# A change to a kernel

A Trainium2 kernel in Tile. Each change is traced through the code before it is run; then its result is given, and at the end why.

## The reference

~~~python
import numpy as np
import jax
import jax.numpy as jnp
def _softmax(x, axis=-1):
    return jax.nn.softmax(x, axis=axis)
def _gelu(x):
    return jax.nn.gelu(x, approximate=True)
def _silu(x):
    return jax.nn.silu(x)
def _sigmoid(x):
    return jax.nn.sigmoid(x)
def _layernorm(x, axis=-1, eps=1e-5):
    m = jnp.mean(x, axis=axis, keepdims=True)
    v = jnp.var(x, axis=axis, keepdims=True)
    return (x - m) / jnp.sqrt(v + eps)
def _scatter_add(tgt, idx, src, axis=0):
    return tgt.at[idx].add(src)
def _segment_sum(src, seg, n):
    return jax.ops.segment_sum(src, seg, n)
kernel_name = 'mk_adj_resnorm_d2_adj_512_afa544'
def setup_inputs(seed: int = 0):
    np.random.seed(seed)
    _w = jnp.asarray
    def _rec_inputs():
        import jax
        import jax.numpy as jnp
        _gk = jax.random.key(seed)
        x = -0.0002928 + 1 * jax.random.normal(jax.random.fold_in(_gk, 1), (64, 256, 512), jnp.float32)
        _a = jax.random.bernoulli(jax.random.fold_in(_gk, 2), 0.125, (256, 256))
        _af = _a.astype(jnp.float32)
        adj = _af
        return x, adj
    x, adj = _rec_inputs()
    def _L0_gnn_setup():
        import jax, jax.numpy as jnp
        import numpy as np
        B, N, D, H = (4, 2048, 512, 8)
        HD = D // H
        key = jax.random.key(seed)
        ks = jax.random.split(key, 10)
        x = jax.random.normal(ks[0], (B, N, D), dtype=jnp.float32)
        adj = (jax.random.uniform(ks[1], (N, N)) < 0.1).astype(jnp.float32)
        s = 1.0 / np.sqrt(D)
        Wq = jax.random.normal(ks[2], (D, D), dtype=jnp.float32) * s
        Wk = jax.random.normal(ks[3], (D, D), dtype=jnp.float32) * s
        Wv = jax.random.normal(ks[4], (D, D), dtype=jnp.float32) * s
        Wo = jax.random.normal(ks[5], (D, D), dtype=jnp.float32) * s
        bq = jnp.zeros((D,), jnp.float32)
        bk = jnp.zeros((D,), jnp.float32)
        bv = jnp.zeros((D,), jnp.float32)
        bo = jnp.zeros((D,), jnp.float32)
        return {'x': x, 'adj': adj, 'Wq': Wq, 'bq': bq, 'Wk': Wk, 'bk': bk, 'Wv': Wv, 'bv': bv, 'Wo': Wo, 'bo': bo}
    _L0_gnn_all = _L0_gnn_setup()
    _L0_gnn_in = {k: v for k, v in _L0_gnn_all.items() if k in ('Wq', 'bq', 'Wk', 'bk', 'Wv', 'bv', 'Wo', 'bo', )}
    del _L0_gnn_all
    def _L1_gnn_setup():
        import jax, jax.numpy as jnp
        import numpy as np
        B, N, D, O = (8, 4096, 512, 512)
        key = jax.random.key(seed)
        k1, k2, k3, k4 = jax.random.split(key, 4)
        x = jax.random.normal(k1, (B, N, D), dtype=jnp.float32)
        adj = jax.random.uniform(k2, (N, N), dtype=jnp.float32)
        weight = jax.random.normal(k3, (D, O), dtype=jnp.float32) * 0.02
        bias = jax.random.normal(k4, (O,), dtype=jnp.float32) * 0.02
        return {'x': x, 'adj': adj, 'weight': weight, 'bias': bias}
    _L1_gnn_all = _L1_gnn_setup()
    _L1_gnn_in = {k: v for k, v in _L1_gnn_all.items() if k in ('weight', 'bias', )}
    del _L1_gnn_all
    return {
        "x": x,
        "adj": adj,
        "L0_gnn_Wq": _L0_gnn_in["Wq"],
        "L0_gnn_bq": _L0_gnn_in["bq"],
        "L0_gnn_Wk": _L0_gnn_in["Wk"],
        "L0_gnn_bk": _L0_gnn_in["bk"],
        "L0_gnn_Wv": _L0_gnn_in["Wv"],
        "L0_gnn_bv": _L0_gnn_in["bv"],
        "L0_gnn_Wo": _L0_gnn_in["Wo"],
        "L0_gnn_bo": _L0_gnn_in["bo"],
        "L1_gnn_weight": _L1_gnn_in["weight"],
        "L1_gnn_bias": _L1_gnn_in["bias"],
    }
def reference(x, adj, L0_gnn_Wq, L0_gnn_bq, L0_gnn_Wk, L0_gnn_bk, L0_gnn_Wv, L0_gnn_bv, L0_gnn_Wo, L0_gnn_bo, L1_gnn_weight, L1_gnn_bias):
    import jax
    import jax.numpy as jnp
    def _L0_gnn_ref(x, adj, Wq, bq, Wk, bk, Wv, bv, Wo, bo):
        import jax, jax.numpy as jnp
        import numpy as np
        B, N, D, H = (4, 2048, 512, 8)
        HD = D // H
        b, n, d = x.shape
        q = (x @ Wq + bq).reshape(b, n, H, HD)
        k = (x @ Wk + bk).reshape(b, n, H, HD)
        v = (x @ Wv + bv).reshape(b, n, H, HD)
        scores = jnp.einsum('bqhd,bkhd->bhqk', q, k) / jnp.sqrt(jnp.float32(HD))
        scores = scores + (1.0 - adj)[None, None, :, :] * -1000000000.0
        attn = jax.nn.softmax(scores, axis=-1)
        out = jnp.einsum('bhqk,bkhd->bqhd', attn, v).reshape(b, n, d)
        return out @ Wo + bo
    def _L1_gnn_ref(x, adj, weight, bias):
        import jax, jax.numpy as jnp
        import numpy as np
        B, N, D, O = (8, 4096, 512, 512)
        y = jnp.einsum('nm,bmd->bnd', adj, x)
        out = jnp.einsum('bnd,do->bno', y, weight) + bias
        return out
    x = _layernorm(x + _L0_gnn_ref(x, adj, L0_gnn_Wq, L0_gnn_bq, L0_gnn_Wk, L0_gnn_bk, L0_gnn_Wv, L0_gnn_bv, L0_gnn_Wo, L0_gnn_bo), axis=-1)
    x = _layernorm(x + _L1_gnn_ref(x, adj, L1_gnn_weight, L1_gnn_bias), axis=-1)
    return x
~~~

## The kernel

This version passes the check below.

~~~python
import math
from contextlib import ExitStack
import concourse.bass as bass
import concourse.tile as tile
from concourse import mybir
from concourse.masks import make_identity
F32 = mybir.dt.float32
F32R = mybir.dt.float32r
I32 = mybir.dt.int32
AF = mybir.ActivationFunctionType
OP = mybir.AluOpType
AX = mybir.AxisListType
P = 128
H = 8
EPS = 1e-5
FINE = 4096.0
RHO = 4095 / 4096
CUT = 4096 / 4095 * (1 - 2.0 ** -13)
MASKED = -1000000000.0
RANGE = 1e15
def tile_adj_resnorm(tc, x, adj, wq, bq, wk, bk, wv, bv, wo, bo, w1, b1, out):
    good = fast(tc, x, adj, wq, bq, wk, bk, wv, bv, wo, bo, w1, b1, out)
    with tc.If(good < P):
        general(tc, x, adj, wq, bq, wk, bk, wv, bv, wo, bo, w1, b1, out)
def fast(tc, x, adj, wq, bq, wk, bk, wv, bv, wo, bo, w1, b1, out):
    nc = tc.nc
    B, N, D = x.shape
    HD = D // H
    DC = D // P
    NC = N // P
    NP = B // 2
    HF = D // 2
    assert B % 2 == 0 and B > 4 and D == 512 and N == 256 and HD == 64
    qscale = 1.0 / math.sqrt(HD)
    xc = x.rearrange("(t b) (c p) d -> t b c p d", b=2, p=P)
    xb = x.rearrange("(t b) (m i) (d q j) -> t d q i (b m) j", b=2, i=32, d=DC, q=4)
    xr = x.rearrange("(t b) (c p) d -> t p b c d", b=2, p=P)
    outr = out.rearrange("(t b) (c p) d -> t b p c d", b=2, p=P)
    ctx = ExitStack()
    pool = lambda name, bufs, **kw: ctx.enter_context(tc.tile_pool(name=name, bufs=bufs, **kw))
    cpool = pool("consts", 1)
    one = pool("one", 1)
    two = pool("two", 2)
    four = pool("four", 4)
    wring = pool("wr", 6)
    scratch = pool("scratch", 1, space=bass.MemoryType.DRAM)
    small = pool("small", 2)
    ps_at = pool("ps_at", 5, space=bass.MemoryType.PSUM)
    ps_mm = pool("ps_mm", 3, space=bass.MemoryType.PSUM)
    XC, XF, XP, R, Q, K, V, E, SM, O, SET, HL, ST, LN = ({} for _ in range(14))
    RAW, SCRATCH, W = {}, {}, {}
    def load_x(p, i):
        if p < NP:
            t = XC[p, i] = four.tile([P, D], F32, name="x")
            for q in range(4):
                nc.sync.dma_start(t[q * 32:(q + 1) * 32].rearrange("i (m j) -> i m j", j=32), xb[p, i, q])
    def load_r(p):
        if p < NP:
            t = two.tile([P, 2, NC, D], F32, name="r")
            nc.sync.dma_start(t, xr[p])
            R[p] = [t[:, b] for b in range(2)]
    def by_partition(b, name):
        t = cpool.tile([P, DC], F32, name=name)
        nc.sync.dma_start(t, b.rearrange("(c p) -> p c", p=P))
        return t
    def on_all(b, name):
        t = cpool.tile([P, D], F32, name=name)
        nc.sync.dma_start(t, b.partition_broadcast(P))
        return t
    STAGES = [("v", 0), ("qk1", 0), ("qk0", 1)]
    for p in range(1, NP):
        STAGES += [("v", p), ("qk1", p), ("o", p - 1), *([("qk0", p + 1)] if p + 1 < NP else []), ("l", p - 1)]
    STAGES += [("o", NP - 1), ("l", NP - 1)]
    ended = [0]
    def ring(name):
        return [wring.tile([P, 2, 2, D], F32R, name="wr") for _ in range(3)]
    def load_w(stage):
        name, p = stage
        if stage not in W and not (p == NP - 1 and name in "ol"):
            W[stage] = ring(name)
            for i in range(3):
                nc.gpsimd.dma_start(W[stage][i], SCRATCH[name, i])
    def end_stage():
        ended[0] += 1
        if ended[0] + 1 < len(STAGES) and ended[0] > 1:
            load_w(STAGES[ended[0] + 1])
    def split(raw, parts):
        high, low, diff = parts
        nc.scalar.activation(high, raw, AF.Copy, scale=CUT)
        nc.vector.scalar_tensor_tensor(low, high.bitcast(F32), -RHO, raw, op0=OP.mult, op1=OP.add)
        nc.vector.scalar_tensor_tensor(diff, high.bitcast(F32), -1 / FINE, low.bitcast(F32), op0=OP.mult, op1=OP.add)
        nc.scalar.activation(low, low.bitcast(F32), AF.Copy, scale=FINE / RHO)
    def keep(name, i, k, part):
        if (name, i) not in SCRATCH:
            SCRATCH[name, i] = scratch.tile([P, 2, 2, D], F32, name=f"{name}{i}")
        to = SCRATCH[name, i] if k is None else SCRATCH[name, i][:, k // 2, k % 2]
        nc.sync.dma_start(to, part.bitcast(F32))
    def split_in_ring(stage, k):
        name, p = stage
        if k == 0:
            W[stage] = ring(name)
        t = [w[:, k // 2, k % 2] for w in W[stage]]
        if name == "v":
            split(RAW["v", k], t)
        else:
            g, which = int(name[2]), "qk"[k // 2]
            raw = RAW[which][:, 2 * (k % 2):2 * (k % 2) + 2, g * HF:(g + 1) * HF]
            split(raw, [u.rearrange("p (k e) -> p k e", k=2) for u in t])
        if k == DC - 1:
            for i in range(3):
                keep(name, i, None, W[stage][i])
    def split_aside(name, k):
        t = [four.tile([P, D], F32R, name="sh") for _ in range(3)]
        split(RAW[name, k], t)
        for i in range(3):
            keep(name, i, k, t[i])
    ones = cpool.tile([P, 32], F32, name="ones")
    nc.gpsimd.memset(ones, 1.0)
    rows0 = []
    for i in range(4):
        t = four.tile([P, D], F32, name="o")
        nc.sync.dma_start(t, xc[0, i // 2, i % 2])
        rows0.append(t)
    for which, w in (("q", wq), ("k", wk)):
        RAW[which] = two.tile([P, DC, D], F32, name="r")
        nc.scalar.dma_start(RAW[which][:, :, 0:HF], w.rearrange("(c p) e -> p c e", p=P)[:, :, 0:HF])
    ident = one.tile([P, P], F32, name="z")
    make_identity(nc, ident)
    nc.scalar.activation(small.tile([P, 1], F32, name="table"), ones[:, 0:1], AF.Exp)
    bq_s, bk_s = by_partition(bq, "bq"), by_partition(bk, "bk")
    for k in range(DC):
        RAW["v", k] = four.tile([P, D], F32, name="sh")
        nc.sync.dma_start(RAW["v", k], wv[k * P:(k + 1) * P])
    for which, w in (("q", wq), ("k", wk)):
        nc.scalar.dma_start(RAW[which][:, :, HF:], w.rearrange("(c p) e -> p c e", p=P)[:, :, HF:])
    adj_s = two.tile([P, NC, N], F32, name="vc")
    nc.sync.dma_start(adj_s, adj.rearrange("(c p) m -> p c m", p=P))
    for i in range(4):
        load_x(1, i)
    for k in range(DC):
        RAW["o", k] = four.tile([P, D], F32, name="sl")
        nc.sync.dma_start(RAW["o", k], wo[k // 2 * HF:(k // 2 + 1) * HF].rearrange("(h a i) e -> a h i e", h=4, a=2)[k % 2])
    bv_s = cpool.tile([P, DC], F32, name="bv")
    for d in range(DC):
        nc.sync.dma_start(bv_s[:, d:d + 1], bv.rearrange("(g h a i u) -> g a h i u", h=4, a=2, i=32, u=1)[d // 2, d % 2])
    bo_s, b1_s = on_all(bo, "bo"), on_all(b1, "b1")
    for k in range(DC):
        RAW["l", k] = four.tile([P, D], F32, name="sd")
        nc.sync.dma_start(RAW["l", k], w1[k * P:(k + 1) * P])
    power = cpool.tile([P, 2], F32, name="power")
    nc.gpsimd.memset(power, -0.5)
    adjT = cpool.tile([P, NC, N], F32R, name="adjT")
    mask = adjT.bitcast(F32)
    acc = cpool.tile([P, 2, N // 32], F32, name="acc")
    def adj_t():
        pt = ps_mm.tile([P, NC, N], F32, name="mm")
        for mc in range(NC):
            for c in range(NC):
                nc.tensor.transpose(pt[:, mc, c * P:(c + 1) * P], adj_s[:, c, mc * P:(mc + 1) * P], ident)
        nc.vector.tensor_copy(adjT, pt)
        square = two.tile([P, NC, N], F32, name="vc")
        nc.vector.tensor_tensor(square, adj_s, adj_s, op=OP.mult)
        nc.vector.tensor_tensor(square, square, adj_s, op=OP.not_equal)
        nc.vector.memset(acc, 0.0)
        nc.vector.tensor_reduce(acc[:, 0, 0:1], square, AX.XY, OP.max)
        nc.vector.tensor_scalar(acc, acc, RANGE * RANGE, None, op0=OP.mult)
    def bv_wo():
        wide = one.tile([P, DC, P], F32, name="z")
        nc.vector.tensor_copy(wide, bv_s[:, :, None].to_broadcast([P, DC, P]))
        pm = ps_mm.tile([P, D], F32, name="mm")
        for d in range(DC):
            nc.tensor.matmul(pm, wide[:, d, :], RAW["o", d], start=d == 0, stop=d == DC - 1)
        nc.vector.tensor_tensor(bo_s, bo_s, pm, op=OP.add)
    def x_first(i):
        if i == 0:
            for d in range(DC):
                if d % 2 == 0:
                    t = one.tile([P, 2, D], F32, name=f"e{2 + d // 2}")
                XF[0, d] = t[:, d % 2]
        pt = ps_mm.tile([P, DC, P], F32, name="mm")
        for d in range(DC):
            nc.tensor.transpose(pt[:, d, :], rows0[i][:, d * P:(d + 1) * P], ident)
        for d in range(DC):
            to = XF[0, d][:, i * P:(i + 1) * P]
            if d % 2:
                nc.scalar.activation(to, pt[:, d], AF.Copy)
            else:
                nc.vector.tensor_copy(to, pt[:, d])
    def x_t(p, k):
        if p < NP:
            XF[p, k] = two.tile([P, D], F32, name="xT")
            nc.vector.transpose(XF[p, k], XC.pop((p, k)))
            load_x(p + 1, k)
    def x_high(p, k):
        if p < NP:
            XP[p, k] = [four.tile([P, D], F32R, name=n) for n in ("high", "low", "diff")]
            nc.scalar.activation(XP[p, k][0], XF[p, k], AF.Copy, scale=CUT)
    def rest(parts, a):
        high, low, diff = parts
        nc.vector.scalar_tensor_tensor(low, high.bitcast(F32), -RHO, a, op0=OP.mult, op1=OP.add)
        nc.vector.scalar_tensor_tensor(diff, low.bitcast(F32), -FINE, high.bitcast(F32), op0=OP.mult, op1=OP.add)
    def x_rest(p, k):
        if p < NP:
            rest(XP[p, k], XF.pop((p, k)) if p else XF[p, k])
    def set_high(name, p, b, half, a):
        free = p == NP - 1 and (name, half) != ("o", 0) and (name, b) != ("l", 1)
        names = ("high", "low", "diff") if free else ("sh", "sl", "sd")
        t = SET[name, p, b, half] = [four.tile([P, 2, N], F32R, name=n) for n in names]
        nc.scalar.activation(t[0], a, AF.Copy, scale=CUT)
    def o_high(p, b, g):
        if 0 <= p < NP:
            set_high("o", p, b, g, O[p, b, g])
    def o_rest(p, b, g):
        if 0 <= p < NP:
            rest(SET["o", p, b, g], O.pop((p, b, g)))
    def operands(name, p, j, k):
        cols = slice(j * P, (j + 1) * P)
        if name == "v":
            pairs = [(XP[p, k][i][:, cols], W["v", p][i][:, k // 2, k % 2]) for i in range(3)]
        elif name in "qk":
            g, c = divmod(j, 2)
            if p == 0 and g == 0:
                return [(RAW[name][:, k, cols], XF[p, k])]
            e = slice(c * P, (c + 1) * P)
            w = [t[:, "qk".index(name)].rearrange("p s (k e) -> p (s k) e", k=2)[:, k, e] for t in W[f"qk{g}", p]]
            pairs = [(w[i], XP[p, k][i]) for i in range(3)]
        else:
            b, c = divmod(j, 2)
            t = SET[name, p, b, k // 2]
            pairs = [(t[i][:, k % 2, c * P:(c + 1) * P], W[name, min(p, NP - 2)][i][:, k // 2, k % 2]) for i in range(3)]
        return [pairs[i] for i in (1, 0, 2)]
    def product(name, p, j):
        pm = ps_mm.tile([P, D], F32, name="mm")
        pairs = [operands(name, p, j, k) for k in range(DC)]
        n = len(pairs[0])
        for i in range(n):
            for k in range(DC):
                nc.tensor.matmul(pm, *pairs[k][i], start=i == 0 and k == 0, stop=i == n - 1 and k == DC - 1)
        scale = RHO if n == 3 else 1.0
        b, c = divmod(j, 2)
        if name in "ol":
            r = R[p][b][:, c]
            if c == 0:
                ST[p, name, b] = two.tile([P, 2], F32, name="sums")
            nc.vector.scalar_tensor_tensor(r, pm, scale, r, op0=OP.mult, op1=OP.add, accum_out=ST[p, name, b][:, c:c + 1])
        elif name == "v":
            if c == 0:
                V[p, b] = two.tile([P, NC, D], F32, name="v")
            nc.scalar.activation(V[p, b][:, c], pm, AF.Copy, scale=scale)
        else:
            T, bias = (K, bk_s) if name == "k" else (Q, bq_s)
            if c == 0:
                T[p, b] = two.tile([P, 2, 2, N], F32, name=name + "T")
            nc.scalar.activation(T[p, b][:, c].rearrange("p b i -> p (b i)"), pm, AF.Identity, bias=bias[:, j:j + 1], scale=scale)
    def values(p, g, between=()):
        if not 0 <= p < NP:
            for f, *args in between:
                f(*args)
            return
        at = ps_at.tile([P, 2, N], F32, name="at")
        for b in range(2):
            sm = SM.pop((p, g, b))
            for h in range(4):
                nc.tensor.matmul(at[h * 32:(h + 1) * 32, b, :], ones, sm[:, h % 2, h // 2, :], start=True, stop=True)
        zc = one.tile([P, 2, N], F32, name="zc")
        nc.scalar.activation(zc, at, AF.Copy)
        for f, *args in between:
            f(*args)
        vc = []
        for b in range(2):
            at = ps_at.tile([P, 2, N], F32, name="at")
            for a in range(2):
                for kc in range(NC):
                    for h in range(4):
                        col = g * HF + h * HD + a * 32
                        nc.tensor.matmul(at[h * 32:(h + 1) * 32, a, :], V[p, b][:, kc, col:col + 32],
                                         E[p, g, b, kc][:, h % 2, h // 2, :], start=kc == 0, stop=kc == NC - 1)
            vc.append(two.tile([P, 2, N], F32, name="vc"))
            nc.scalar.activation(vc[b], at, AF.Copy)
        n = 2 * N // 32
        z = one.tile([P, 2 * N], F32, name="z")
        nc.vector.transpose(z, zc.rearrange("p b n -> p (b n)"))
        z1 = z.rearrange("p (j k) -> p j k", k=32)[:, :, 0]
        rz = small.tile([P, n], F32, name="rz")
        nc.vector.reciprocal(rz, z1)
        rs = one.tile([P, 2, N], F32, name="zc")
        nc.vector.transpose(rs.rearrange("p b n -> p (b n)"), rz[:, :, None].to_broadcast([P, n, 32]))
        seen = small.tile([P, n], F32, name="seen")
        nc.gpsimd.tensor_tensor(seen, rz, z1, op=OP.add)
        total = acc.rearrange("p b j -> p (b j)")
        nc.gpsimd.tensor_tensor(total, total, seen, op=OP.add)
        for b in range(2):
            O[p, b, g] = four.tile([P, 2, N], F32, name="o")
            nc.vector.tensor_tensor(O[p, b, g], vc[b], rs[:, b, None].to_broadcast([P, 2, N]), op=OP.mult)
    def scores(p, g):
        if not 0 <= p < NP:
            return
        for b in range(2):
            for kc in range(NC):
                sc = [ps_at.tile([P, 2, N], F32, name="at") for s in range(2)]
                for a in range(2):
                    for s in range(2):
                        r = slice(s * HD, (s + 1) * HD)
                        nc.tensor.matmul(sc[s][:, a, :], K[p, g][r, a, b, kc * P:(kc + 1) * P], Q[p, g][r, a, b, :],
                                         start=True, stop=True)
                e = E[p, g, b, kc] = one.tile([P, 2, 2, N], F32, name=f"e{2 * b + kc}")
                for s in range(2):
                    nc.scalar.activation(e[:, s], sc[s], AF.Exp, scale=qscale)
    def masked(p, g, b, kc):
        if 0 <= p < NP:
            e = E[p, g, b, kc].rearrange("p s a n -> p (s a) n")
            nc.vector.tensor_tensor(e, e, mask[:, kc:kc + 1, :].to_broadcast([P, 4, N]), op=OP.mult)
    def summed(p, g, b):
        if 0 <= p < NP:
            sm = SM[p, g, b] = two.tile([P, 2, 2, N], F32, name="sm")
            nc.vector.tensor_tensor(sm, E[p, g, b, 0], E[p, g, b, 1], op=OP.add)
    def masks(p, g, b):
        return [(masked, p, g, b, 0), (masked, p, g, b, 1), (summed, p, g, b)]
    def biased(p, b, bias):
        if 0 <= p < NP:
            nc.vector.tensor_tensor(R[p][b], R[p][b], bias[:, None, :].to_broadcast([P, NC, D]), op=OP.add)
    def with_bo(p, b):
        biased(p, b, bo_s)
    def with_b1(p, b):
        biased(p, b, b1_s)
    def mean(p, name, b):
        if 0 <= p < NP:
            t = LN[p, name, b] = [small.tile([P, 2], F32, name=n) for n in ("mean", "squares", "rstd", "less")]
            nc.vector.tensor_scalar(t[0], ST.pop((p, name, b)), -1 / D, None, op0=OP.mult)
    def squared(p, name, j):
        if 0 <= p < NP:
            b, c = divmod(j, 2)
            t = LN[p, name, b]
            waste = one.tile([P, D], mybir.dt.bfloat16, name="waste")
            nc.scalar.activation(waste, R[p][b][:, c], AF.Square, bias=t[0][:, c:c + 1], accum_out=t[1][:, c:c + 1])
    def inverse(p, name, b):
        if 0 <= p < NP:
            t = LN[p, name, b]
            nc.vector.tensor_scalar(t[1], t[1], 1 / D, EPS, op0=OP.mult, op1=OP.add)
            nc.gpsimd.tensor_tensor(t[2], t[1], power, op=OP.pow)
    def less(p, name, b):
        if 0 <= p < NP:
            t = LN[p, name, b]
            nc.vector.tensor_tensor(t[3], t[0], t[2], op=OP.mult)
    def normed(p, name, j):
        if 0 <= p < NP:
            b, c = divmod(j, 2)
            t, r = LN[p, name, b], R[p][b][:, c]
            nc.scalar.activation(r, r, AF.Identity, scale=t[2][:, c:c + 1], bias=t[3][:, c:c + 1])
            if name == "l":
                if p == NP - 1:
                    nc.sync.dma_start(outr[p, b, :, c], r)
                elif c:
                    nc.sync.dma_start(outr[p, b], R[p][b])
                if j == 3:
                    load_r(p + 2)
    def hl_high(p, b, half):
        if 0 <= p < NP:
            t = HL[p, b, half] = two.tile([P, 2, NC, HF], F32R, name="hl")
            nc.scalar.activation(t[:, 0], R[p][b][:, :, half * HF:(half + 1) * HF], AF.Copy)
    def hl_low(p, b, half):
        if 0 <= p < NP:
            t = HL[p, b, half]
            nc.vector.tensor_tensor(t[:, 1], R[p][b][:, :, half * HF:(half + 1) * HF], t[:, 0].bitcast(F32), op=OP.subtract)
    def adj_x(p, b, half):
        if 0 <= p < NP:
            t = HL.pop((p, b, half))
            pm = ps_mm.tile([P, 2, N], F32, name="mm")
            for j in range(2):
                for mc in range(NC):
                    for i in range(2):
                        nc.tensor.matmul(pm[:, j, :], t[:, i, mc, j * P:(j + 1) * P], adjT[:, mc, :],
                                         start=mc == 0 and i == 0, stop=mc == NC - 1 and i == 1)
            set_high("l", p, b, half, pm)
            rest(SET["l", p, b, half], pm)
    def do(*tasks):
        for t in tasks:
            for f, *args in (t if isinstance(t, list) else [t]):
                f(*args)
    def block(name, p, j):
        if 0 <= p < NP:
            product(name, p, j)
    def stage_end(p):
        if 0 <= p < NP:
            end_stage()
    def first(w):
        q, n = w - 1, w + 1
        values(q, 1, [(squared, q - 1, "l", 2), (squared, q - 1, "l", 3)])
        scores(w, 0)
        do((inverse, q - 1, "l", 1), masks(w, 0, 0),
           (o_high, q, 0, 1), (o_high, q, 1, 1), (block, "v", w, 0), (o_rest, q, 0, 1), (o_rest, q, 1, 1),
           (less, q - 1, "l", 1), masks(w, 0, 1),
           (block, "v", w, 1), (normed, q - 1, "l", 2), (normed, q - 1, "l", 3),
           (with_bo, q, 0), (with_bo, q, 1),
           (block, "v", w, 2), (x_t, n, 0), (block, "v", w, 3), (x_t, n, 1), (stage_end, w),
           (block, "q", w, 2), (block, "k", w, 2), (block, "q", w, 3), (block, "k", w, 3), (stage_end, w),
           (x_high, n, 0), (x_high, n, 1),
           (block, "o", q, 0), (x_rest, n, 0), (x_t, n, 2), (x_high, n, 2),
           (block, "o", q, 1), (mean, q, "o", 0), (squared, q, "o", 0), (squared, q, "o", 1),
           (x_rest, n, 1), (x_t, n, 3), (inverse, q, "o", 0), (x_high, n, 3),
           (block, "o", q, 2), (x_rest, n, 2), (less, q, "o", 0), (normed, q, "o", 0), (normed, q, "o", 1),
           (block, "o", q, 3), (mean, q, "o", 1), (x_rest, n, 3), (hl_high, q, 0, 0), (hl_high, q, 0, 1), (stage_end, q))
    def second(w):
        q, n = w - 1, w + 1
        values(w, 0, [(squared, q, "o", 2), (squared, q, "o", 3), (hl_low, q, 0, 0), (hl_low, q, 0, 1)])
        scores(w, 1)
        do((inverse, q, "o", 1), (with_b1, q, 0),
           (block, "q", n, 0), (less, q, "o", 1), (normed, q, "o", 2), (normed, q, "o", 3),
           (adj_x, q, 0, 0), masks(w, 1, 0),
           (block, "k", n, 0), (hl_high, q, 1, 0), (hl_high, q, 1, 1), (hl_low, q, 1, 0), (hl_low, q, 1, 1),
           (adj_x, q, 0, 1), masks(w, 1, 1)[:1],
           (block, "q", n, 1), (with_b1, q, 1),
           (adj_x, q, 1, 0), (block, "k", n, 1), (stage_end, n), (adj_x, q, 1, 1), masks(w, 1, 1)[1:],
           (block, "l", q, 0), (block, "l", q, 1), (mean, q, "l", 0), (squared, q, "l", 0), (squared, q, "l", 1),
           (o_high, w, 0, 0), (inverse, q, "l", 0), (o_rest, w, 0, 0),
           (block, "l", q, 2), (less, q, "l", 0), (normed, q, "l", 0), (normed, q, "l", 1),
           (block, "l", q, 3), (mean, q, "l", 1), (o_high, w, 1, 0), (o_rest, w, 1, 0), (stage_end, q))
    def start():
        do(*((x_first, i) for i in range(4)))
        do((block, "q", 0, 0), (split_in_ring, ("v", 0), 0), (block, "k", 0, 0), (split_in_ring, ("v", 0), 1),
           (x_high, 0, 0), (x_high, 0, 1), (x_rest, 0, 0), (x_rest, 0, 1),
           (block, "q", 0, 1), (split_in_ring, ("v", 0), 2), (block, "k", 0, 1), (split_in_ring, ("v", 0), 3),
           (x_high, 0, 2), (x_high, 0, 3), (x_rest, 0, 2), (x_rest, 0, 3), (adj_t,))
        scores(0, 0)
        qk = lambda g, p: [(split_in_ring, (f"qk{g}", p), k) for k in range(4)]
        o, l = ([(split_aside, n, k) for k in range(4)] for n in "ol")
        do((block, "v", 0, 0), qk(1, 0)[:2], (block, "v", 0, 1), qk(1, 0)[2:], masks(0, 0, 0),
           (block, "v", 0, 2), (block, "v", 0, 3), (stage_end, 0), masks(0, 0, 1), qk(0, 1)[:2], (x_t, 1, 0), (x_t, 1, 1),
           (block, "q", 0, 2), (block, "k", 0, 2), qk(0, 1)[2:], (block, "q", 0, 3), (block, "k", 0, 3), (stage_end, 0),
           (x_high, 1, 0), (x_high, 1, 1), (x_rest, 1, 0), (x_rest, 1, 1), (x_t, 1, 2), (x_t, 1, 3),
           (x_high, 1, 2), (x_high, 1, 3), (x_rest, 1, 2), (x_rest, 1, 3))
        values(0, 0)
        scores(0, 1)
        do((bv_wo,), (block, "q", 1, 0), masks(0, 1, 0), o[:2], (block, "k", 1, 0), o[2:], masks(0, 1, 1),
           (block, "q", 1, 1), l[:2], (load_r, 0), (load_r, 1), (block, "k", 1, 1), (stage_end, 0), l[2:],
           (o_high, 0, 0, 0), (o_rest, 0, 0, 0), (o_high, 0, 1, 0), (o_rest, 0, 1, 0))
    def last():
        p, q = NP - 1, NP - 2
        values(p, 0, [(squared, q, "o", 2), (squared, q, "o", 3), (hl_low, q, 0, 0), (hl_low, q, 0, 1)])
        scores(p, 1)
        do((inverse, q, "o", 1), (with_b1, q, 0), (less, q, "o", 1),
           (normed, q, "o", 2), (normed, q, "o", 3), (adj_x, q, 0, 0), (adj_x, q, 0, 1),
           masks(p, 1, 0), (hl_high, q, 1, 0), (hl_high, q, 1, 1), (hl_low, q, 1, 0), (hl_low, q, 1, 1), (with_b1, q, 1),
           (block, "l", q, 0), masks(p, 1, 1), (block, "l", q, 1),
           (adj_x, q, 1, 0), (adj_x, q, 1, 1),
           (mean, q, "l", 0), (squared, q, "l", 0), (squared, q, "l", 1), (inverse, q, "l", 0),
           (o_high, p, 0, 0), (o_rest, p, 0, 0), (o_high, p, 1, 0), (o_rest, p, 1, 0))
        values(p, 1)
        do((less, q, "l", 0), (o_high, p, 0, 1), (o_rest, p, 0, 1), (o_high, p, 1, 1), (o_rest, p, 1, 1),
           (block, "l", q, 2), (normed, q, "l", 0), (normed, q, "l", 1), (with_bo, p, 0),
           (block, "o", p, 0), (with_bo, p, 1), (block, "o", p, 1), (mean, p, "o", 0), (squared, p, "o", 0), (squared, p, "o", 1),
           (inverse, p, "o", 0), (less, p, "o", 0), (normed, p, "o", 0), (normed, p, "o", 1),
           (block, "o", p, 2), (hl_high, p, 0, 0), (hl_high, p, 0, 1), (hl_low, p, 0, 0), (hl_low, p, 0, 1),
           (block, "o", p, 3), (mean, p, "o", 1), (squared, p, "o", 2), (squared, p, "o", 3), (inverse, p, "o", 1), (less, p, "o", 1),
           (normed, p, "o", 2), (normed, p, "o", 3),
           (block, "l", q, 3), (mean, q, "l", 1), (adj_x, p, 0, 0), (adj_x, p, 0, 1),
           (hl_high, p, 1, 0), (hl_high, p, 1, 1), (hl_low, p, 1, 0), (hl_low, p, 1, 1), (with_b1, p, 0), (with_b1, p, 1),
           (squared, q, "l", 2), (squared, q, "l", 3), (inverse, q, "l", 1), (less, q, "l", 1),
           (block, "l", p, 0), (adj_x, p, 1, 0), (adj_x, p, 1, 1), (block, "l", p, 1),
           (normed, q, "l", 2), (normed, q, "l", 3),
           (mean, p, "l", 0), (squared, p, "l", 0), (squared, p, "l", 1), (inverse, p, "l", 0), (less, p, "l", 0),
           (block, "l", p, 2), (normed, p, "l", 0), (normed, p, "l", 1), (block, "l", p, 3), (mean, p, "l", 1),
           (squared, p, "l", 2), (squared, p, "l", 3), (inverse, p, "l", 1), (less, p, "l", 1),
           (normed, p, "l", 2), (normed, p, "l", 3))
    PE, DVE, ACT = mybir.EngineType.PE, mybir.EngineType.DVE, mybir.EngineType.Activation
    with tc.manual_schedule(engines={PE}):
        start()
    with tc.manual_schedule(engines={PE, DVE, ACT}):
        for w in range(1, NP):
            first(w)
            if w < NP - 1:
                second(w)
    with tc.manual_schedule(engines={PE}):
        last()
    good = one.tile([P, 2, N // 32], F32, name="z")
    nc.vector.tensor_scalar(good, acc, RANGE, None, op0=OP.is_le)
    least = small.tile([P, 1], F32, name="table")
    nc.vector.tensor_reduce(least, good, AX.XY, OP.min)
    count = ps_mm.tile([P, 1], F32, name="mm")
    nc.tensor.matmul(count[0:32], ones, least, start=True, stop=True)
    n_good = small.tile([1, 1], mybir.dt.int32, name="n_good")
    nc.vector.tensor_copy(n_good, count[0:1])
    got = nc.values_load(n_good[0:1, 0:1], min_val=0, max_val=P,
                         skip_runtime_bounds_check_because="it counts partitions")
    ctx.close()
    return got
def general(tc, x, adj, wq, bq, wk, bk, wv, bv, wo, bo, w1, b1, out):
    nc = tc.nc
    B, N, D = x.shape
    DC, NC, G, HG = D // P, N // P, 2, H // 2
    xr = x.rearrange("b (c p) d -> b p c d", p=P)
    outr = out.rearrange("b (c p) d -> b p c d", p=P)
    with ExitStack() as ctx:
        cpool = ctx.enter_context(tc.tile_pool(name="g_consts", bufs=1))
        work = ctx.enter_context(tc.tile_pool(name="g_work", bufs=1))
        small = ctx.enter_context(tc.tile_pool(name="g_small", bufs=2))
        ps_sc = ctx.enter_context(tc.tile_pool(name="g_sc", bufs=1, space=bass.MemoryType.PSUM))
        ps_mm = ctx.enter_context(tc.tile_pool(name="g_mm", bufs=2, space=bass.MemoryType.PSUM))
        ident = cpool.tile([P, P], F32, name="g_ident")
        make_identity(nc, ident)
        def weights(w, name):
            t = cpool.tile([P, DC, D], F32, name=name)
            nc.sync.dma_start(t, w.rearrange("(c p) e -> p c e", p=P))
            return t
        def on_all(b, name):
            t = cpool.tile([P, D], F32, name=name)
            nc.sync.dma_start(t, b.partition_broadcast(P))
            return t
        def by_partition(b, name):
            t = cpool.tile([P, DC], F32, name=name)
            nc.sync.dma_start(t, b.rearrange("(c p) -> p c", p=P))
            return t
        wq_s, wk_s, wv_s = weights(wq, "g_wq"), weights(wk, "g_wk"), weights(wv, "g_wv")
        wo_s, w1_s = weights(wo, "g_wo"), weights(w1, "g_w1")
        bq_s, bk_s = by_partition(bq, "g_bq"), by_partition(bk, "g_bk")
        bv_s, bo_s, b1_s = on_all(bv, "g_bv"), on_all(bo, "g_bo"), on_all(b1, "g_b1")
        adj_s = cpool.tile([P, NC, N], F32, name="g_adj")
        nc.sync.dma_start(adj_s, adj.rearrange("(c p) m -> p c m", p=P))
        mask = cpool.tile([P, NC, N], F32, name="g_mask")
        nc.vector.tensor_scalar(mask, adj_s, -1.0, 1.0, op0=OP.mult, op1=OP.add)
        nc.vector.tensor_scalar(mask, mask, MASKED, None, op0=OP.mult)
        adjT = cpool.tile([P, NC, N], F32, name="g_adjT")
        pt = ps_mm.tile([P, NC, N], F32, name="g_mm")
        for mc in range(NC):
            for c in range(NC):
                nc.tensor.transpose(pt[:, mc, c * P:(c + 1) * P], adj_s[:, c, mc * P:(mc + 1) * P], ident)
        nc.vector.tensor_copy(adjT, pt)
        power = cpool.tile([P, 1], F32, name="g_power")
        nc.gpsimd.memset(power, -0.5)
        def flipped(to, rows, c):
            pt = ps_mm.tile([P, DC, P], F32, name="g_mm")
            for d in range(DC):
                nc.tensor.transpose(pt[:, d, :], rows[:, c, d * P:(d + 1) * P], ident)
            nc.vector.tensor_copy(to[:, :, c * P:(c + 1) * P], pt)
        def product(left, right, n):
            pm = ps_mm.tile([P, n], F32, name="g_mm")
            for d in range(DC):
                nc.tensor.matmul(pm, left(d), right(d), start=d == 0, stop=d == DC - 1)
            return pm
        def layer_norm(y, res, pm):
            nc.vector.tensor_tensor(y, pm, res, op=OP.add)
            st = small.tile([P, nc.vector.BN_STATS_DIM], F32, name="g_st")
            nc.vector.bn_stats(st, y)
            mv = small.tile([P, nc.vector.BN_AGGR_DIM], F32, name="g_mv")
            nc.vector.bn_aggr(mv, st)
            ve = small.tile([P, 1], F32, name="g_ve")
            nc.vector.tensor_scalar(ve, mv[:, 1:2], EPS, None, op0=OP.add)
            rstd = small.tile([P, 1], F32, name="g_rstd")
            nc.gpsimd.tensor_tensor(rstd, ve, power, op=OP.pow)
            nc.vector.tensor_scalar(y, y, mv[:, 0:1], rstd, op0=OP.subtract, op1=OP.mult)
        with tc.For_i(0, B, 1) as i:
            X = work.tile([P, NC, D], F32, name="g_x")
            nc.sync.dma_start(X, xr[bass.ds(i, 1)].rearrange("o p c d -> p (o c) d"))
            XT = work.tile([P, DC, N], F32, name="g_xT")
            for c in range(NC):
                flipped(XT, X, c)
            QT = work.tile([P, DC, N], F32, name="g_qT")
            KT = work.tile([P, DC, N], F32, name="g_kT")
            for w, b, to in ((wq_s, bq_s, QT), (wk_s, bk_s, KT)):
                for c in range(DC):
                    pm = product(lambda d: w[:, d, c * P:(c + 1) * P], lambda d: XT[:, d, :], N)
                    nc.vector.tensor_scalar(to[:, c, :], pm, b[:, c:c + 1], None, op0=OP.add)
            nc.vector.tensor_scalar(QT, QT, 1.0 / math.sqrt(D // H), None, op0=OP.mult)
            V = work.tile([P, NC, D], F32, name="g_v")
            for c in range(NC):
                pm = product(lambda d: XT[:, d, c * P:(c + 1) * P], lambda d: wv_s[:, d, :], D)
                nc.vector.tensor_tensor(V[:, c, :], pm, bv_s, op=OP.add)
                nc.vector.tensor_tensor(X[:, c, :], X[:, c, :], bo_s, op=OP.add)
            O = work.tile([P, NC, D], F32, name="g_o")
            for c in range(NC):
                for g in range(G):
                    sc = ps_sc.tile([P, 2, HG // 2, N], F32, name="g_sc")
                    for a in range(HG // 2):
                        for s in range(2):
                            r = slice(s * 64, (s + 1) * 64)
                            nc.tensor.matmul(sc[:, s, a, :], QT[r, g * 2 + a, c * P:(c + 1) * P],
                                             KT[r, g * 2 + a, :], start=True, stop=True)
                    e = work.tile([P, HG, N], F32, name="g_e")
                    nc.vector.tensor_tensor(e, sc.rearrange("p s a n -> p (s a) n"),
                                            mask[:, c:c + 1, :].to_broadcast([P, HG, N]), op=OP.add)
                    top = small.tile([P, HG], F32, name="g_top")
                    nc.vector.tensor_reduce(top, e, AX.X, OP.max, negate=True)
                    total = small.tile([P, HG], F32, name="g_total")
                    for j in range(HG):
                        nc.scalar.activation(e[:, j, :], e[:, j, :], AF.Exp, bias=top[:, j:j + 1],
                                             accum_out=total[:, j:j + 1])
                    rs = small.tile([P, HG], F32, name="g_rs")
                    nc.vector.reciprocal(rs, total)
                    eT = work.tile([P, NC, HG, P], F32, name="g_eT")
                    for kc in range(NC):
                        pt = ps_mm.tile([P, HG, P], F32, name="g_mm")
                        for j in range(HG):
                            nc.tensor.transpose(pt[:, j, :], e[:, j, kc * P:(kc + 1) * P], ident)
                        nc.vector.tensor_copy(eT[:, kc], pt)
                    pv = ps_mm.tile([P, HG, 64], F32, name="g_mm")
                    for j in range(HG):
                        h = g * HG + 2 * (j % 2) + j // 2
                        for kc in range(NC):
                            nc.tensor.matmul(pv[:, j, :], eT[:, kc, j, :], V[:, kc, h * 64:(h + 1) * 64],
                                             start=kc == 0, stop=kc == NC - 1)
                    for j in range(HG):
                        h = g * HG + 2 * (j % 2) + j // 2
                        nc.vector.tensor_scalar(O[:, c, h * 64:(h + 1) * 64], pv[:, j, :], rs[:, j:j + 1], None,
                                                op0=OP.mult)
            for c in range(NC):
                flipped(XT, O, c)
            for c in range(NC):
                pm = product(lambda d: XT[:, d, c * P:(c + 1) * P], lambda d: wo_s[:, d, :], D)
                layer_norm(X[:, c, :], X[:, c, :], pm)
            for d in range(DC):
                pm = ps_mm.tile([P, N], F32, name="g_mm")
                for mc in range(NC):
                    nc.tensor.matmul(pm, X[:, mc, d * P:(d + 1) * P], adjT[:, mc, :], start=mc == 0,
                                     stop=mc == NC - 1)
                nc.vector.tensor_copy(QT[:, d, :], pm)
            for c in range(NC):
                nc.vector.tensor_tensor(X[:, c, :], X[:, c, :], b1_s, op=OP.add)
                pm = product(lambda d: QT[:, d, c * P:(c + 1) * P], lambda d: w1_s[:, d, :], D)
                layer_norm(V[:, c, :], X[:, c, :], pm)
            nc.sync.dma_start(outr[bass.ds(i, 1)].rearrange("o p c d -> p (o c) d"), V)
_INS = ['x', 'adj', 'L0_gnn_Wq', 'L0_gnn_bq', 'L0_gnn_Wk', 'L0_gnn_bk', 'L0_gnn_Wv', 'L0_gnn_bv',
        'L0_gnn_Wo', 'L0_gnn_bo', 'L1_gnn_weight', 'L1_gnn_bias']
_OUTS = [((64, 256, 512), 'float32')]
def kernel(**inputs):
    import numpy as _np
    import concourse.bacc as _bacc
    import concourse.tile as _tile
    from concourse import mybir as _mybir
    from concourse.bass_utils import run_bass_kernel_spmd as _run
    nc = _bacc.Bacc("TRN2", target_bir_lowering=False, num_devices=1)
    arrays, args = {}, []
    for name in _INS:
        a = _np.ascontiguousarray(inputs[name])
        arrays[f"in_{name}_dram"] = a
        args.append(nc.dram_tensor(f"in_{name}_dram", a.shape, _mybir.dt.from_np(a.dtype), kind="ExternalInput").ap())
    for i, (shape, dtype) in enumerate(_OUTS):
        dt = _mybir.dt.from_np(_np.dtype(dtype))
        args.append(nc.dram_tensor(f"out_{i}_dram", shape, dt, kind="ExternalOutput").ap())
    with _tile.TileContext(nc) as tc:
        tile_adj_resnorm(tc, *args)
    r = _run(nc, [arrays], core_ids=[0])
    got = tuple(r.results[0][f"out_{i}_dram"] for i in range(len(_OUTS)))
    return got[0]
~~~

## The check

Each version is built for the chip and then run in the instruction-level simulator with its race detector on. The run must end, and the outputs must be finite and agree with the reference within bounds. A version can fail by a data race, a semaphore race, a deadlock, NaN or inf, wrong values, a read of memory that it has not written, or a refusal by the build. The simulator fills memory that was never written with NaN and refuses most reads of bytes that still belong to an earlier tile. Tile gives a tile its slot at its first write; tiles of one tag take their slots in the order in which the code first writes them, while other ready work may be reordered; a deadlock over slots is found when the kernel is built.

## Change 1, to the kernel above

~~~diff
--- before.py
+++ after.py
@@ -48,7 +48,7 @@
     ps_at = pool("ps_at", 5, space=bass.MemoryType.PSUM)
     ps_mm = pool("ps_mm", 3, space=bass.MemoryType.PSUM)
     XC, XF, XP, R, Q, K, V, E, SM, O, SET, HL, ST, LN = ({} for _ in range(14))
-    RAW, SCRATCH, W = {}, {}, {}
+    RAW, SCRATCH, W, ASIDE, SPARE = {}, {}, {}, {}, []
     def load_x(p, i):
         if p < NP:
             t = XC[p, i] = four.tile([P, D], F32, name="x")
@@ -56,7 +56,7 @@
                 nc.sync.dma_start(t[q * 32:(q + 1) * 32].rearrange("i (m j) -> i m j", j=32), xb[p, i, q])
     def load_r(p):
         if p < NP:
-            t = two.tile([P, 2, NC, D], F32, name="r")
+            t = SPARE.pop() if SPARE else two.tile([P, 2, NC, D], F32, name="r")
             nc.sync.dma_start(t, xr[p])
             R[p] = [t[:, b] for b in range(2)]
     def by_partition(b, name):
@@ -84,9 +84,10 @@
         ended[0] += 1
         if ended[0] + 1 < len(STAGES) and ended[0] > 1:
             load_w(STAGES[ended[0] + 1])
-    def split(raw, parts):
+    def split_high(raw, parts):
+        nc.scalar.activation(parts[0], raw, AF.Copy, scale=CUT)
+    def split_rest(raw, parts):
         high, low, diff = parts
-        nc.scalar.activation(high, raw, AF.Copy, scale=CUT)
         nc.vector.scalar_tensor_tensor(low, high.bitcast(F32), -RHO, raw, op0=OP.mult, op1=OP.add)
         nc.vector.scalar_tensor_tensor(diff, high.bitcast(F32), -1 / FINE, low.bitcast(F32), op0=OP.mult, op1=OP.add)
         nc.scalar.activation(low, low.bitcast(F32), AF.Copy, scale=FINE / RHO)
@@ -95,23 +96,37 @@
             SCRATCH[name, i] = scratch.tile([P, 2, 2, D], F32, name=f"{name}{i}")
         to = SCRATCH[name, i] if k is None else SCRATCH[name, i][:, k // 2, k % 2]
         nc.sync.dma_start(to, part.bitcast(F32))
-    def split_in_ring(stage, k):
-        name, p = stage
-        if k == 0:
+    def in_ring(f, name, p, k):
+        stage = name, p
+        if stage not in W:
             W[stage] = ring(name)
         t = [w[:, k // 2, k % 2] for w in W[stage]]
         if name == "v":
-            split(RAW["v", k], t)
+            f(RAW["v", k], t)
         else:
             g, which = int(name[2]), "qk"[k // 2]
             raw = RAW[which][:, 2 * (k % 2):2 * (k % 2) + 2, g * HF:(g + 1) * HF]
-            split(raw, [u.rearrange("p (k e) -> p k e", k=2) for u in t])
-        if k == DC - 1:
+            f(raw, [u.rearrange("p (k e) -> p k e", k=2) for u in t])
+        if f is split_rest and k == DC - 1:
             for i in range(3):
                 keep(name, i, None, W[stage][i])
-    def split_aside(name, k):
-        t = [four.tile([P, D], F32R, name="sh") for _ in range(3)]
-        split(RAW[name, k], t)
+    def ring_high(name, p, k):
+        in_ring(split_high, name, p, k)
+    def ring_rest(name, p, k):
+        in_ring(split_rest, name, p, k)
+    def aside_high(name, k):
+        if name == "o":
+            t = [four.tile([P, D], F32R, name=("sh", "sd")[(3 * k + i) % 2]) for i in range(3)]
+        else:
+            if k == 0:
+                SPARE.append(two.tile([P, 2, NC, D], F32, name="r"))
+            slots = [(3 * k + i) % 4 for i in range(3)]
+            t = [SPARE[0].bitcast(F32R)[:, u // 2, u % 2] for u in slots]
+        ASIDE[name, k] = t
+        split_high(RAW[name, k], t)
+    def aside_rest(name, k):
+        t = ASIDE.pop((name, k))
+        split_rest(RAW[name, k], t)
         for i in range(3):
             keep(name, i, k, t[i])
     ones = cpool.tile([P, 32], F32, name="ones")
@@ -145,7 +160,9 @@
         nc.sync.dma_start(bv_s[:, d:d + 1], bv.rearrange("(g h a i u) -> g a h i u", h=4, a=2, i=32, u=1)[d // 2, d % 2])
     bo_s, b1_s = on_all(bo, "bo"), on_all(b1, "b1")
     for k in range(DC):
-        RAW["l", k] = four.tile([P, D], F32, name="sd")
+        if k % 2 == 0:
+            raw_l = two.tile([P, 2, D], F32, name="hl")
+        RAW["l", k] = raw_l[:, k % 2]
         nc.sync.dma_start(RAW["l", k], w1[k * P:(k + 1) * P])
     power = cpool.tile([P, 2], F32, name="power")
     nc.gpsimd.memset(power, -0.5)
@@ -158,6 +175,7 @@
             for c in range(NC):
                 nc.tensor.transpose(pt[:, mc, c * P:(c + 1) * P], adj_s[:, c, mc * P:(mc + 1) * P], ident)
         nc.vector.tensor_copy(adjT, pt)
+    def square_adj():
         square = two.tile([P, NC, N], F32, name="vc")
         nc.vector.tensor_tensor(square, adj_s, adj_s, op=OP.mult)
         nc.vector.tensor_tensor(square, square, adj_s, op=OP.not_equal)
@@ -383,17 +401,18 @@
     def stage_end(p):
         if 0 <= p < NP:
             end_stage()
-    def first(w):
+    def first(w, rest=([], []), more=[[]] * 5):
         q, n = w - 1, w + 1
         values(q, 1, [(squared, q - 1, "l", 2), (squared, q - 1, "l", 3)])
         scores(w, 0)
-        do((inverse, q - 1, "l", 1), masks(w, 0, 0),
+        do((inverse, q - 1, "l", 1), masks(w, 0, 0), *rest,
            (o_high, q, 0, 1), (o_high, q, 1, 1), (block, "v", w, 0), (o_rest, q, 0, 1), (o_rest, q, 1, 1),
            (less, q - 1, "l", 1), masks(w, 0, 1),
            (block, "v", w, 1), (normed, q - 1, "l", 2), (normed, q - 1, "l", 3),
            (with_bo, q, 0), (with_bo, q, 1),
-           (block, "v", w, 2), (x_t, n, 0), (block, "v", w, 3), (x_t, n, 1), (stage_end, w),
-           (block, "q", w, 2), (block, "k", w, 2), (block, "q", w, 3), (block, "k", w, 3), (stage_end, w),
+           (block, "v", w, 2), (x_t, n, 0), (block, "v", w, 3), more[0], (x_t, n, 1), (stage_end, w),
+           (block, "q", w, 2), more[1], (block, "k", w, 2), more[2], (block, "q", w, 3), more[3],
+           (block, "k", w, 3), more[4], (stage_end, w),
            (x_high, n, 0), (x_high, n, 1),
            (block, "o", q, 0), (x_rest, n, 0), (x_t, n, 2), (x_high, n, 2),
            (block, "o", q, 1), (mean, q, "o", 0), (squared, q, "o", 0), (squared, q, "o", 1),
@@ -406,8 +425,8 @@
         scores(w, 1)
         do((inverse, q, "o", 1), (with_b1, q, 0),
            (block, "q", n, 0), (less, q, "o", 1), (normed, q, "o", 2), (normed, q, "o", 3),
-           (adj_x, q, 0, 0), masks(w, 1, 0),
-           (block, "k", n, 0), (hl_high, q, 1, 0), (hl_high, q, 1, 1), (hl_low, q, 1, 0), (hl_low, q, 1, 1),
+           (hl_high, q, 1, 0), (hl_high, q, 1, 1), (hl_low, q, 1, 0), (hl_low, q, 1, 1), (adj_x, q, 0, 0),
+           (block, "k", n, 0), masks(w, 1, 0),
            (adj_x, q, 0, 1), masks(w, 1, 1)[:1],
            (block, "q", n, 1), (with_b1, q, 1),
            (adj_x, q, 1, 0), (block, "k", n, 1), (stage_end, n), (adj_x, q, 1, 1), masks(w, 1, 1)[1:],
@@ -415,25 +434,26 @@
            (o_high, w, 0, 0), (inverse, q, "l", 0), (o_rest, w, 0, 0),
            (block, "l", q, 2), (less, q, "l", 0), (normed, q, "l", 0), (normed, q, "l", 1),
            (block, "l", q, 3), (mean, q, "l", 1), (o_high, w, 1, 0), (o_rest, w, 1, 0), (stage_end, q))
+    def pairs_of(high, rest, *args):
+        h, r = ([(f, *args, k) for k in range(4)] for f in (high, rest))
+        return h[:2], r[:1] + h[2:3] + r[1:2] + h[3:], r[2:]
     def start():
-        do(*((x_first, i) for i in range(4)))
-        do((block, "q", 0, 0), (split_in_ring, ("v", 0), 0), (block, "k", 0, 0), (split_in_ring, ("v", 0), 1),
-           (x_high, 0, 0), (x_high, 0, 1), (x_rest, 0, 0), (x_rest, 0, 1),
-           (block, "q", 0, 1), (split_in_ring, ("v", 0), 2), (block, "k", 0, 1), (split_in_ring, ("v", 0), 3),
-           (x_high, 0, 2), (x_high, 0, 3), (x_rest, 0, 2), (x_rest, 0, 3), (adj_t,))
+        do(*((x_first, i) for i in range(4)), *((x_high, 0, i) for i in range(4)))
+        v, qk1, qk0 = (pairs_of(ring_high, ring_rest, *stage) for stage in STAGES[:3])
+        o = pairs_of(aside_high, aside_rest, "o")
+        do((block, "q", 0, 0), (x_rest, 0, 0), (x_rest, 0, 1), v[0], (block, "k", 0, 0), (x_rest, 0, 2), v[1],
+           (block, "q", 0, 1), (x_rest, 0, 3), v[2], (block, "k", 0, 1), (adj_t,))
         scores(0, 0)
-        qk = lambda g, p: [(split_in_ring, (f"qk{g}", p), k) for k in range(4)]
-        o, l = ([(split_aside, n, k) for k in range(4)] for n in "ol")
-        do((block, "v", 0, 0), qk(1, 0)[:2], (block, "v", 0, 1), qk(1, 0)[2:], masks(0, 0, 0),
-           (block, "v", 0, 2), (block, "v", 0, 3), (stage_end, 0), masks(0, 0, 1), qk(0, 1)[:2], (x_t, 1, 0), (x_t, 1, 1),
-           (block, "q", 0, 2), (block, "k", 0, 2), qk(0, 1)[2:], (block, "q", 0, 3), (block, "k", 0, 3), (stage_end, 0),
-           (x_high, 1, 0), (x_high, 1, 1), (x_rest, 1, 0), (x_rest, 1, 1), (x_t, 1, 2), (x_t, 1, 3),
-           (x_high, 1, 2), (x_high, 1, 3), (x_rest, 1, 2), (x_rest, 1, 3))
-        values(0, 0)
+        do(masks(0, 0, 0), (block, "v", 0, 0), qk1[0], (block, "v", 0, 1), qk1[1], (block, "v", 0, 2), qk1[2],
+           (block, "v", 0, 3), (stage_end, 0), masks(0, 0, 1), (square_adj,),
+           (block, "q", 0, 2), qk0[0], (block, "k", 0, 2), qk0[1], (x_t, 1, 0), (x_t, 1, 1),
+           (block, "q", 0, 3), qk0[2], (x_high, 1, 0), (x_high, 1, 1), (block, "k", 0, 3), (stage_end, 0),
+           (x_rest, 1, 0), (x_rest, 1, 1), (load_r, 0))
+        values(0, 0, [(x_t, 1, 2), (x_t, 1, 3), (x_high, 1, 2), (x_high, 1, 3)])
         scores(0, 1)
-        do((bv_wo,), (block, "q", 1, 0), masks(0, 1, 0), o[:2], (block, "k", 1, 0), o[2:], masks(0, 1, 1),
-           (block, "q", 1, 1), l[:2], (load_r, 0), (load_r, 1), (block, "k", 1, 1), (stage_end, 0), l[2:],
-           (o_high, 0, 0, 0), (o_rest, 0, 0, 0), (o_high, 0, 1, 0), (o_rest, 0, 1, 0))
+        do((bv_wo,), (x_rest, 1, 2), (x_rest, 1, 3), (block, "q", 1, 0), masks(0, 1, 0), (block, "k", 1, 0), masks(0, 1, 1),
+           (block, "q", 1, 1), o[0], (block, "k", 1, 1), (stage_end, 0), o[1])
+        return o[2], [(f, 0, b, 0) for b in range(2) for f in (o_high, o_rest)]
     def last():
         p, q = NP - 1, NP - 2
         values(p, 0, [(squared, q, "o", 2), (squared, q, "o", 3), (hl_low, q, 0, 0), (hl_low, q, 0, 1)])
@@ -463,10 +483,13 @@
            (squared, p, "l", 2), (squared, p, "l", 3), (inverse, p, "l", 1), (less, p, "l", 1),
            (normed, p, "l", 2), (normed, p, "l", 3))
     PE, DVE, ACT = mybir.EngineType.PE, mybir.EngineType.DVE, mybir.EngineType.Activation
-    with tc.manual_schedule(engines={PE}):
-        start()
     with tc.manual_schedule(engines={PE, DVE, ACT}):
-        for w in range(1, NP):
+        left = start()
+        h, r = ([(f, "l", k) for k in range(DC)] for f in (aside_high, aside_rest))
+        first(1, left, (h[:1], r[:1] + h[1:2], r[1:2] + h[2:3], r[2:3] + h[3:], r[3:]))
+        load_r(1)
+        second(1)
+        for w in range(2, NP):
             first(w)
             if w < NP - 1:
                 second(w)
~~~

### Trace

**Step 1. The diff, hunk by hunk.**
- New dicts `ASIDE` and `SPARE`. `load_r` takes a tile from `SPARE` when there is one (tag "r", 2 slots).
- `split` becomes `split_high` (ACT) and `split_rest` (DVE, then ACT).
- `split_in_ring` becomes `in_ring`/`ring_high`/`ring_rest` (tag "wr", 6 slots).
- `split_aside` becomes `aside_high`/`aside_rest`. "o" uses tags "sh" and "sd"; "l" uses quarters of one "r" tile.
- `RAW["l", k]` moves from "sd" to two "hl" tiles.
- `square_adj` leaves `adj_t`, taking the `acc` memset with it.
- `first` gains `rest` and `more`; `second` moves four `hl_*` tasks ahead of `adj_x(q, 0, 0)`.
- `start` is reordered and runs with PE, DVE and ACT in code order; part of it moves into `first(1)`, and `load_r(1)` follows that.

**Step 2. Names and argument shapes.** Does the parameter `rest` of `first` hide the function `rest`? Inside `first` only `o_rest` and `x_rest` are named, and they resolve `rest` in `fast`, so nothing is hidden. `pairs_of(ring_high, ring_rest, "v", 0)` yields `(ring_high, "v", 0, k)`, which matches the signature. The groups are [h0,h1], [r0,h2,r1,h3], [r2,r3], so each high precedes its rest. `left` is two lists, each unpacked by `do`. `more` slices are lists of tuples: h0; r0,h1; r1,h2; r2,h3; r3.

**Step 3. Ring slots.** v takes wr slots 0-2 and qk1 takes 3-5. qk0 of pair 1 reuses 0-2, and `qk0[0]` stands after `block v 0 3`, the last reader besides the `keep` DMAs. `ended` reaches 2 after `block k 0 3` and loads ("v",1) into qk1's slots, whose readers precede it. It reaches 3 after `block k 1 1` and loads ("qk1",1). In `first(1)`, 4 loads ("o",0), 5 loads ("qk0",2), 6 loads ("l",0). The "o" `keep`s end in `*rest`, before `block v 1 0`; the "l" `keep`s end in `more[4]`, before the stage end that loads "l". Every scratch tensor is fully written before its load in code.

**Step 4. "o" parts in "sh"/"sd".** By `(3 * k + i) % 2`, first writes in "sh" are high0, diff0, high2, low1, diff2, low3; in "sd" they are high1, low0, diff1, high3, low2, diff3. RAW v held "sh" and was consumed by `v[2]`. The fifth "sh", diff2, needs high0, which is freed by the DMA after r0; low3 needs diff0, likewise. The fifth "sd", low2, needs a freed slot, such as low0's, freed after r0, or high1's, freed after r1; diff3 needs another. All precede it in code. `SET["o",0,0,0]` then needs the "sl" slot of RAW o 0, last read by `bv_wo` and r0, both earlier.

**Step 5. "l" parts in the spare tile.** RAW q and RAW k hold the two "r" slots, RAW q until `qk0[1]` and RAW k until `qk0[2]`. `load_r(0)` takes the first; `SPARE` is empty then. The spare takes the second at h0. Quarters are k0: 0,1,2; k1: 3,0,1; k2: 2,3,0; k3: 1,2,3. h1 writes quarter 3, while k0 uses 0-2. r1 writes 0 and 1, which k0's `keep` reads; that DMA precedes it in code, so Tile's tracked WAR dependency orders it. h2 on 2, h3 on 1 and r3 on 2,3 follow the same way. `load_r(1)` pops the tile and overwrites it after all `keep`s. Its DMA writes the whole `[P, 2, NC, D]` before `with_bo(1, ...)` in `first(2)`. `load_r(2)` finds `SPARE` empty and waits for R[0].

**Step 6. "hl".** Each `raw_l` is 2·512·4 = 4096 bytes per partition, as is `[2, NC, HF]`. `hl_high(0,0,0)` comes at the end of `first(1)`, after r3 read the last RAW l. No space is added.

**Step 7. Early `x_high(1,0)` on an ordered ACT.** XP[1,0]'s high is the fifth "high" tile and needs XP[0,0], which `block k 0 3` still reads, later in code. Is there a cycle? ACT stops at `x_high`. The PE work of k03 needs qk1 (done), XP[0] (done) and a "mm" slot. The mm order is v03, q02, k02, q03, k03, so k03 reuses q02's slot, whose ACT eviction precedes `x_high`. PE completes k03 without ACT, and `x_high` proceeds. `x_rest(1,0)` on DVE comes after k03 anyway.

**Step 8. The `hl_high` move in `second`.** Both "hl" slots hold (q,0,0) and (q,0,1). `hl_high(q,1,0)` needs the matmuls of `adj_x(q,0,0)`, and `hl_high(q,1,1)` those of `adj_x(q,0,1)`, both later in code. While ACT waits, PE must run adj00, k(n,0), adj01 with no ACT eviction between them. That is three mm tiles against 3 slots. The tile before them, q(n,0), is evicted by ACT ahead of `hl_high`, so adj01 can take its slot. `block o` tiles are evicted by DVE earlier. adj01 reads `hl_low(q,0,1)`, done in `values`. DVE stops at `hl_low(q,1,0)`, but none of those three PE groups needs later DVE work: x_rest(n) ended in `first`. The count closes with no slot to spare. R[q][1] is read after `normed(q,"o",2/3)`, and `with_b1(q,1)` still follows.

**Step 9. Other slots in `start`.** XF[0] sits in e2/e3; its readers (the q/k blocks, x_high and x_rest) precede `scores(0,0)`. "xT": x_t(1,2) needs x_rest(1,0), which is before `values`. "vc": adj_s, square, then vc; `square_adj` precedes `values(0,0)`, so `acc` is cleared before the first GpSimd add. "z": ident, z, wide, z; ident's last use is `adj_t`. "o": rows0, then four O tiles live until the delayed `o_rest`; O(1,0,0) comes only in `second(1)`. "qT"/"kT" wait only on earlier scores.

**Step 10. Engine legality.** The moved instructions keep their engines and operand kinds. `SPARE[0].bitcast(F32R)` is a same-size view with partition dim 0, written by ACT and DVE and stored as F32. No GpSimd operand moves to PSUM, and no matmul grouping changes.

**Step 11. Weighing.** No certain fault appears. The tightest places are `hl_high(q,1,1)` ahead of two `adj_x` calls, closed by the ACT eviction of `block q n 0`, and `x_high(1,0)` ahead of `block k 0 3`, closed by q02's eviction. The riskiest new access is the reuse of the spare tile's quarters, closed by `keep` preceding each rewrite in code. A deadlock is the residual risk; the forecast is a pass.

Verdict before the run: it passes the check (chance of passing: 82 in 100).

### Result

The version passed the check. It also gave the right result on a Trainium2 chip.

## Why change 1 passed

A near version produced NaN or inf:

~~~text
NonfiniteError: l0_1013 has 65536 nan elements, 25%
~~~

From that version to this one:

~~~diff
--- before.py
+++ after.py
@@ -402,5 +402,5 @@
         if 0 <= p < NP:
             end_stage()
-    def first(w, rest=([], []), more=[[]] * 6):
+    def first(w, rest=([], []), more=[[]] * 5):
         q, n = w - 1, w + 1
         values(q, 1, [(squared, q - 1, "l", 2), (squared, q - 1, "l", 3)])
@@ -487,6 +487,6 @@
         left = start()
         h, r = ([(f, "l", k) for k in range(DC)] for f in (aside_high, aside_rest))
-        first(1, left, (h[:1], r[:1] + h[1:2], r[1:2], h[2:3], r[2:3] + h[3:], []))
-        do(r[3:], (load_r, 1))
+        first(1, left, (h[:1], r[:1] + h[1:2], r[1:2] + h[2:3], r[2:3] + h[3:], r[3:]))
+        load_r(1)
         second(1)
         for w in range(2, NP):
~~~

The near version broke at the last part of the "l" weights. `load_w` for `("l", 0)` reads `SCRATCH["l", i]` when `ended` reaches 6: three stages end in `start`, then three in `first(1)`, and `STAGES[7]` is `("l", 0)`. Each of these scratch tensors is filled in quarters by `keep`, called from `aside_rest`, so `r[3:]` must be traced before that third stage end. It is: `more[4]` stands just before the second `(stage_end, w)`.

The near version passed six lists while its body, outside the two differing hunks, used `more[0]` to `more[4]`. Those carried h0; r0, h1; r1; h2; r2, h3. The sixth was an unused `[]`, and r3 came in `do(r[3:], (load_r, 1))` after `first(1)`. The load was therefore traced before the write of quarter `[:, 1, 1]`, and nothing made it wait.

The message fits exactly: scratch `l0` holds 128·2·2·512 = 262144 elements, and one quarter is 65536, or 25%. The rule comes from the code and the message: a dependency orders a read only after a write traced earlier, and the simulator fills memory that was never written with NaN, which the load of this scratch quarter met.

In the original kernel `l[2:]` ran inside `start`, before `first(1)`.

The trace in hindsight. The forecast was right. Step 3 decided it: it counted `ended` to 6 for ("l",0) and placed the last "l" `keep` in `more[4]`, ahead of that stage end. Recounted, its stage numbers, the "sh"/"sd" order of step 4, the quarters of step 5 and the three-slot "mm" counts of steps 7 and 8 all agree with the code. One detail is false: step 1 calls `SPARE` a dict, but the code makes it a list (`[]`), which `SPARE.append(...)` and `SPARE.pop()` use; nothing later in the trace rests on that word. The result settles the deadlock doubt left in step 11 for `hl_high(q,1,1)` and `x_high(1,0)`: the program was built and also ran on the chip. Step 11 named the spare tile's quarters as the riskiest access; the near run failed instead at the late `keep` of the scratch quarter `[:, 1, 1]`. No step rested on left-out lines.

To carry over. When preparation of a staged buffer is spread over later stages, count the stage at which the buffer is first loaded and check that the write of its last part is traced before that load, and that every list handed over is actually used.
